# A change to a kernel

A Trainium2 kernel in raw Bass. Each change is traced through the code before it is run; then its result is given, and at the end why.

## The inputs

From the reference program:

~~~python
kernel_name = 'mk_early_fusion_embed_d1_tok_img768_r4_4c2aba'
~~~

The reference program's inputs, by name, type and shape:

~~~text
x: float32 [16, 3, 112, 112]
x_txt: int32 [16, 128]
L0_tok_W: float32 [192, 768]
L0_tok_b: float32 [192]
L0_txt_color_W: float32 [4, 64]
L0_txt_shape_W: float32 [4, 64]
L0_txt_quantity_W: float32 [4, 64]
L0_txt_special_W: float32 [6, 192]
L0_attn_w_qkv: float32 [576, 192]
L0_attn_w_out: float32 [192, 192]
L0_attn_b_out: float32 [192]
L0_ffn_w1: float32 [192, 96]
L0_ffn_b1: float32 [96]
L0_ffn_w2: float32 [96, 8]
L0_ffn_b2: float32 [8]
L0_ffn_down_w: float32 [8, 192, 256]
L0_ffn_down_b: float32 [8, 256]
L0_ffn_up_w: float32 [8, 256, 192]
L0_ffn_gamma: float32 [192]
L0_ffn_beta: float32 [192]
~~~

## The kernel

This version passes the check below. Parts that the changes do not touch are left out, as marked.

~~~python
from contextlib import ExitStack
import numpy as np
import concourse.bass as bass
from concourse import mybir
F32 = mybir.dt.float32
BF16 = mybir.dt.bfloat16
I32 = mybir.dt.int32
ALU = mybir.AluOpType
ACT = mybir.ActivationFunctionType
AX_X = mybir.AxisListType.X
B = 16
NI, NT = 49, 128
N = NI + NT
T = B * N
C = 192
CP = C // 2
H, D = 12, 16
# ... lines 18 to 21 left out
E, ED = 8, 256
LN_EPS = 1e-5
GATE_EPS = 1e-8
BLK = 472
NBLK = T // BLK
TT = 118
SUB = BLK // TT
TPAD = T + 16
QW = 192
REST = N - 128
PW = 64 + REST
UNITS = 3
PAIRS = H // 2
NPAIR = B * PAIRS
PER = 2 * PAIRS
# ... lines 37 to 45 left out
def wait(eng, sem, value):
    if not (isinstance(value, int) and value <= 0):
        eng.wait_ge(sem, value)
# ... lines 49 to 55 left out
def build(nc, a, out):
    with ExitStack() as ctx:
        def sb(name, shape, dt=F32):
            return ctx.enter_context(nc.sbuf_tensor(name, shape, dt))
        def sem(name):
            return ctx.enter_context(nc.semaphore(name))
        bank = [ctx.enter_context(nc.psum_tensor(f"bank{i}", [128, 512], F32)) for i in range(8)]
        parts_dram = nc.dram_tensor("qk_parts", (3, 2 * C, TPAD), BF16).ap()
        hT = sb("hT", [CP, 2, T])
        hn = sb("hn", [CP, 2, TPAD])
        w_tok = sb("w_tok", [128, KP, C])
        b_tok = sb("b_tok", [CP, 2])
# ... lines 68 to 76 stand in the diff
        w_o = sb("w_o", [128, GROUPS, C])
        b_o = sb("b_o", [CP, 2])
        ident = sb("ident", [128, 128])
# ... lines 80 to 87 stand in the diff
        b2 = sb("b2", [TT, E])
        earlier = sb("earlier", [TT, E, E])
        down_b = sb("down_b", [128, 2 * E])
        gamma = sb("gamma", [TT, C])
        beta = sb("beta", [TT, C])
# ... lines 93 to 99 stand in the diff
            v = area[0:shape[0], at:at + words]
            if dt is not F32:
                v = v.bitcast(dt)
            names = ["x", "y", "z"][:len(shape) - 1]
            if len(names) > 1:
                v = v.rearrange(f"p ({' '.join(names)}) -> p {' '.join(names)}",
                                **dict(zip(names[1:], shape[2:])))
            return v, at + words
# ... lines 108 to 111 left out
        for u in range(2):
            q_st[u], o = carve(area_a, o, [128, H, QW], BF16)
            k_st[u], o = carve(area_a, o, [128, H, N], BF16)
        part, o = [None] * 2, 0
        rest = [None] * 2
        for u in range(2):
            part[u], o = carve(area_b, o, [128, 9, BLK], BF16)
# ... lines 119 to 139 stand in the diff
        neg_max = [sb(f"neg_max{u}", [128, UNITS]) for u in range(2)]
        e1 = [sb(f"e1_{u}", [128, UNITS, N]) for u in range(2)]
        sum1 = [sb(f"sum1_{u}", [128, UNITS]) for u in range(2)]
        rsum1 = [sb(f"rsum1_{u}", [128, UNITS]) for u in range(2)]
        att = [sb(f"att{u}", [128, ATW]) for u in range(2)]
# ... lines 145 to 156 stand in the diff
        rank = sb("rank", [TT, NTILE, E])
        shifted = sb("shifted", [TT, NTILE, E])
        expl = sb("expl", [TT, NTILE, E])
        kept = sb("kept", [TT, NTILE, E])
        sum_k = sb("sum_k", [TT, NTILE])
        sum_e = sb("sum_e", [TT, NTILE])
        gate = sb("gate", [TT, NTILE, E])
        gate_b = sb("gate_b", [TT, SUB, E])
        stats = sb("stats", [TT, SUB, 6])
        mv = sb("mv", [TT, SUB, 2])
        rstd_y = sb("rstd_y", [TT, SUB])
        vy = sb("vy", [TT, SUB])
        patch_in, text_in, const_in = sem("patch_in"), sem("text_in"), sem("const_in")
        expert_w_in = sem("expert_w_in")
# ... lines 171 to 178 stand in the diff
        hnb_in = [sem(f"hnb_in{u}") for u in range(2)]
# ... lines 180 to 191 stand in the diff
        IMG_BLKS, IMG_N = 2, NPATCH // 2
        TXT_BLKS, TXT_B = 4, 4
        def batches_before(tokens):
            return -(-tokens // N)
        def blk(t, n, width=BLK):
            return t[:, :, bass.ds(n * BLK, width)]
        CONSTS = 25
        @block.sync
        def _(sp):
            def load(dst, src, s):
                sp.dma_start(dst, src).then_inc(s, 16)
            load(w_tok[:], a["w_tok"], patch_in)
            load(b_tok[:], a["b_tok"], patch_in)
            for k in range(KP):
                load(x_patch[:, k, :], a["x_patch"][:, k, :], patch_in)
            load(tok_i, a["tokens"].partition_broadcast(VOC), text_in)
            for i in range(4):
                load(table[16 * i:16 * i + 16, 0:64], a["color"][i, :].partition_broadcast(16), text_in)
            for i in range(16):
                load(table[4 * i:4 * i + 4, 64:128], a["shape"][i % 4, :].partition_broadcast(4), text_in)
                load(table[4 * i:4 * i + 4, 128:C], a["quantity"], text_in)
# ... lines 213 to 222 stand in the diff
            load(gamma[:], a["gamma"].partition_broadcast(TT), const_in)
            load(beta[:], a["beta"].partition_broadcast(TT), const_in)
            sp.wait_ge(preset, 1)
            for t in range(9):
                load(parts_dram[t // 3, 128 * (t % 3):128 * (t % 3) + 128, T:TPAD], zero[:], pad_stored)
            for n in range(NBLK):
                sp.wait_ge(part_c, 3 * n + 3)
# ... lines 230 to 232 left out
            sp.wait_ge(hn_done, NBLK)
            for u in range(2):
                sp.wait_ge(parts_stored[u], 48 * NBLK // 2)
            sp.wait_ge(pad_stored, 16 * 9)
            sp.wait_ge(embed_txt, 2 * TXT_BLKS)
            sp.wait_ge(embed_img, 2 * IMG_BLKS)
            def loads(it, first, last):
                for u in range(2):
                    tok = it * (2 * N) + u * N
                    wait(sp, v_mm, 2 * it + u - 1)
                    wait(sp, s_mm, PER * it + PAIRS * (u - 1))
                    load(hn_b[u][:], hn[:, :, bass.ds(tok, QW)], hnb_in[u])
                    for s in range(8):
                        rows = slice(16 * s, 16 * s + 16)
                        load(q_st[u][rows], parts_dram[Q_PART[s], 0:C, bass.ds(tok, QW)]
                             .rearrange("(h d) n -> d h n", d=D), stack_in[u])
                        load(k_st[u][rows], parts_dram[K_PART[s], C:2 * C, bass.ds(tok, N)]
                             .rearrange("(h d) n -> d h n", d=D), stack_in[u])
                if first:
# ... lines 252 to 273 stand in the diff
            mm, tp = nc.tensor.matmul, nc.tensor.transpose
            pe.wait_ge(patch_in, 16 * (2 + KP))
            for i in range(IMG_BLKS):
                for m in range(2):
                    for k in range(KP):
                        last = mm(bank[2 * i + m][0:CP, 0:IMG_N], w_tok[:, k, CP * m:CP * m + CP],
                                  x_patch[:, k, IMG_N * i:IMG_N * (i + 1)], start=(k == 0), stop=(k == KP - 1))
                    last.then_inc(embed_mm, 1)
            pe.wait_ge(text_in, 16 * (1 + 4 + 32 + 3))
            pe.wait_ge(onehot_done, 1)
            for i in range(TXT_BLKS):
                for m in range(2):
# ... lines 286 to 288 left out
                    mm(bank[4 + q % 3][0:CP, 0:512], table[:, CP * m:CP * m + CP],
                       onehot[:, 512 * i:512 * i + 512], start=True, stop=True).then_inc(embed_mm, 1)
            def norm(base, n):
                for u in range(2):
                    if base:
                        pe.wait_ge(h_added, batches_before((n + u + 1) * BLK))
# ... lines 295 to 311 stand in the diff
                    pe.wait_ge(hn_done, n + u + 1)
                    for t in range(3):
                        q = 3 * (n + u) + t
                        if q >= 3:
                            pe.wait_ge(rest_a, q - 2)
                        for c in range(2):
                            last = mm(bank[4 + t][:, 0:BLK], w_qk[:, c, 128 * t:128 * t + 128],
                                      hn[:, c, (n + u) * BLK:(n + u + 1) * BLK], start=(c == 0), stop=(c == 1))
                        last.then_inc(qk_mm, 1)
            def attention(it, first, last_it):
                def live(k, unit=1):
                    return (not first or k >= 0) and (not last_it or k < PER // unit)
                def scores(k):
# ... lines 325 to 327 left out
                    wait(pe, exp1_a, PER * it + k - 1)
# ... lines 329 to 333 left out
                    wait(pe, exp1_b, PER * it + k)
                    for e in range(2):
                        last = mm(bank[2][64 * e:64 * e + 64, 0:N], q_st[u][:, h + e, 128:QW],
                                  k_st[u][:, h + e, :], start=True, stop=True)
                    last.then_inc(s_mm, 1)
                def transposes(k):
                    pe.wait_ge(att_done, PER * it + k + 1)
                    wait(pe, exp2_done, PER * it + k)
# ... lines 342 to 348 left out
                    tp(bank[4][:, 0:128], t[:, 128:256], ident[:]).then_inc(tr_mm, 1)
                def values(k):
                    h, u, j = 2 * (k % PAIRS), k // PAIRS % 2, 2 * (k % 2)
                    pe.wait_ge(exp2_done, PER * it + k + 1)
                    if k % 2 == 0:
                        wait(pe, o_out, PER // 2 * it + k // 2)
                    if k % PAIRS == 0:
                        pe.wait_ge(v_out, 2 * it + k // PAIRS + 1)
# ... lines 357 to 359 left out
                    mm(o[:, 0:N], v_hi[u][0:REST, h // 2, :], hi[0:REST, 0:N], start=False, stop=True)
                    o = bank[5][32 * j + 32:32 * j + 64, :]
                    for dst, at in ((slice(0, 128), 128 + PW), (slice(128, N), 192)):
                        w = dst.stop - dst.start
                        mm(o[:, dst], v_lo[u][:, h + 1, :], lo[:, at:at + w], start=True, stop=False)
                        last = mm(o[:, dst], v_hi[u][64:PW, h // 2, :], hi[64:PW, dst],
                                  start=False, stop=True)
# ... lines 367 to 374 stand in the diff
                    wait(pe, h_added, 2 * it + b - 2)
                    halves = w_v[:, :, :].rearrange("p c (i e d) -> p c e i d", e=2, d=D)
                    for c in range(2):
                        mm(bank[7][:, 0:C], hn_b[u][:, c, 0:128], w_v[:, c, :], start=(c == 0), stop=(c == 1))
                    for e in range(2):
                        for c in range(2):
                            last = mm(bank[7][64 * e:64 * e + 64, C:C + CP], hn_b[u][:, c, 128:QW],
                                      halves[:, c, e], start=(c == 0), stop=(c == 1))
                    last.then_inc(v_mm, 1)
                def out_proj(b):
                    pe.wait_ge(onorm_done, PER // 2 * it + GROUPS * b + GROUPS)
                    pe.wait_ge(v_out, 2 * it + (min(b + 3, 2) if last_it else b + 3))
                    wait(pe, h_added, 2 * it + b)
                    for m in range(2):
                        for g in range(GROUPS):
                            last = mm(bank[7][0:CP, N * m:N * m + N], w_o[:, g, CP * m:CP * m + CP],
                                      o_norm[b % 2][:, g, :], start=(g == 0), stop=(g == GROUPS - 1))
                    last.then_inc(proj_mm, 1)
                for s in pair_steps(first, last_it):
                    if first and s == -2:
                        v_proj(0)
                    if live(s + 2):
                        scores(s + 2)
                    if live(s):
                        transposes(s)
                    if live(s - 1):
# ... lines 401 to 406 stand in the diff
                        out_proj((s - 10) // PAIRS)
            looped(pe, attention)
            for n in range(0, NBLK, 2):
                norm(NBLK, n)
                for u in range(2):
                    pe.wait_ge(hn_done, NBLK + n + u + 1)
                    for c in range(2):
                        last = mm(bank[4 + u][0:CP, 0:BLK], w1[:, c, :], hn[:, c, (n + u) * BLK:(n + u + 1) * BLK],
                                  start=(c == 0), stop=(c == 1))
                    last.then_inc(g1_mm, 1)
                for u in range(2):
                    pe.wait_ge(g1_done, n + u + 1)
                    wait(pe, logit_done, n + u)
                    for s in range(SUB):
                        last = mm(bank[6][0:TT, E * s:E * s + E], g1[u][:, TT * s:TT * s + TT], w2[:],
                                  start=True, stop=True)
                    last.then_inc(logit_mm, 1)
            pe.wait_ge(expert_w_in, 32)
            pe.wait_ge(logit_done, NBLK)
            def experts(i, first):
                def down(e):
                    for half in range(2):
                        q = 2 * e + half
                        if not (first and q < 4):
                            pe.wait_ge(z_done, 2 * E * i + q - 3)
                        for c in range(2):
                            last = mm(bank[q % 4][:, 0:BLK], w_down[:, c, ED * e + 128 * half:][:, 0:128],
                                      hn[:, c, bass.ds(i * BLK, BLK)], start=(c == 0), stop=(c == 1))
# ... lines 435 to 443 stand in the diff
                        for half in range(2):
                            last = mm(bank[4 + 2 * (e % 2) + s // 2][0:TT, C * (s % 2):C * (s % 2) + C],
                                      z[e % 2][:, half, TT * s:TT * s + TT], w_up[:, 2 * e + half, :],
# ... lines 447 to 460 stand in the diff
                    up(e)
            experts(0, True)
            with pe.Fori(1, NBLK, 1) as i:
                experts(i, False)
        @block.scalar
        def _(act):
            fn = nc.scalar.activation
            act.wait_ge(patch_in, 16 * (2 + KP))
            for i in range(IMG_BLKS):
                for m in range(2):
                    act.wait_ge(embed_mm, 2 * i + m + 1)
                    dst = hT[:, m, i * 8 * N:(i + 1) * 8 * N].rearrange("p (b n) -> p b n", n=N)[:, :, 0:NI]
# ... lines 473 to 485 stand in the diff
                    if n >= 2:
                        act.wait_ge(parts_stored[u], 24 * n)
                    for t in range(3):
                        q = 3 * (n + u) + t
                        act.wait_ge(qk_mm, q + 1)
                        fn(part[u][:, t, :], bank[4 + t][:, 0:BLK], ACT.Copy,
                           scale=qk_scale[:, t:t + 1]).then_inc(part_a, 1)
                        act.wait_ge(rest_a, q + 1)
                        fn(part[u][:, 3 + t, :], rest[u][:, t, :], ACT.Copy).then_inc(part_b, 1)
            def attention(it, first, last_it):
                def live(k, unit=1):
                    return (not first or k >= 0) and (not last_it or k < PER // unit)
                def exp1(k):
                    act.wait_ge(max_done, PER * it + k + 1)
                    src = [bank[k % 2][:, 0:N], bank[k % 2][:, N:2 * N], bank[2][:, 0:N]]
                    for w in (2, 0, 1):
                        ins = fn(e1[k % 2][:, w, :], src[w], ACT.Exp, bias=neg_max[k % 2][:, w:w + 1],
                                 accum_out=sum1[k % 2][:, w:w + 1])
                        if w == 2:
                            ins.then_inc(exp1_b, 1)
                    ins.then_inc(exp1_a, 1)
                def exp2(k):
                    act.wait_ge(tr_mm, PER * it + k + 1)
                    wait(act, pv_mm, PER * it + k - 1)
                    fn(p_lo[k % 2][:], bank[3][:, 0:T0W], ACT.Exp)
                    fn(p_hi[k % 2][:], bank[4][:, 0:N], ACT.Exp).then_inc(exp2_done, 1)
                def out_raw(g):
# ... lines 513 to 522 stand in the diff
                    fn(v_hi[b % 2][:, :, 0:D], bank[7][:, C:C + CP].rearrange("p (h d) -> p h d", d=D),
                       ACT.Copy).then_inc(v_out, 1)
                for s in pair_steps(first, last_it):
                    if first and s == -1:
# ... lines 527 to 534 stand in the diff
                        exp2(s - 1)
# ... lines 536 to 541 stand in the diff
                    act.wait_ge(g1_mm, n + u + 1)
                    fn(g1[u][:], bank[4 + u][0:CP, 0:BLK], ACT.Gelu, bias=b1[:]).then_inc(g1_done, 1)
            act.wait_ge(route_dve, 1)
            fn(expl[:], shifted[:], ACT.Exp).then_inc(route_exp, 1)
            def experts(i, first):
                for e in range(E):
                    for half in range(2):
                        act.wait_ge(down_mm, 2 * E * i + 2 * e + half + 1)
                        if half == 0 and not (first and e < 2):
# ... lines 551 to 562 stand in the diff
        @block.vector
# ... lines 564 to 573 stand in the diff
                .then_inc(onehot_done, 1)
            for i in range(TXT_BLKS):
                for m in range(2):
                    q = 2 * i + m
                    dve.wait_ge(embed_mm, 2 * IMG_BLKS + q + 1)
                    dst = hT[:, m, i * TXT_B * N:(i + 1) * TXT_B * N].rearrange("p (b n) -> p b n", n=N)[:, :, NI:N]
                    v.scalar_tensor_tensor(
# ... lines 581 to 599 stand in the diff
                for t in range(3):
                    dve.wait_ge(part_a, 3 * n + t + 1)
                    if n >= 2 and t == 0:
                        dve.wait_ge(part_c, 3 * (n - 1))
                    v.scalar_tensor_tensor(
# ... lines 605 to 611 stand in the diff
                def live(k, unit=1):
                    return (not first or k >= 0) and (not last_it or k < PER // unit)
                def maxima(k):
                    dve.wait_ge(s_mm, PER * it + k + 1)
# ... lines 616 to 619 left out
                def normalise(k):
                    dve.wait_ge(exp1_a, PER * it + k + 1)
                    v.reciprocal(rsum1[k % 2][:], sum1[k % 2][:]).then_inc(rsum_done, 1)
                    wait(dve, tr_mm, PER * it + k - 1)
                    dve.wait_ge(rsum_done, PER * it + k + 1)
                    for w, (at, mask) in enumerate(((0, mask_a), (AT1, mask_r), (AT2, mask_b))):
                        ins = v.scalar_tensor_tensor(
# ... lines 627 to 636 stand in the diff
                        h = hT[:, m, bass.ds(it * (2 * N) + b * N, N)]
                        ins = v.scalar_tensor_tensor(out=h, in0=bank[7][0:CP, N * m:N * m + N],
                                                     scalar=b_o[:, m:m + 1], in1=h, op0=ALU.add, op1=ALU.add)
                    ins.then_inc(h_added, 1)
# ... lines 641 to 646 stand in the diff
                        normalise(s)
                    if (s - 11) % PAIRS == 0 and live((s - 11) // PAIRS, PAIRS):
                        add_out((s - 11) // PAIRS)
            looped(dve, attention)
            def logits(n):
                dve.wait_ge(logit_mm, n + 1)
# ... lines 653 to 663 stand in the diff
            of_e = logit[:].unsqueeze(3).to_broadcast([TT, NTILE, E, E])
            of_j = logit[:].unsqueeze(2).to_broadcast([TT, NTILE, E, E])
            flat = [TT, NTILE, E * E]
# ... lines 667 to 670 left out
            v.tensor_tensor(shifted[:], logit[:], top[:].unsqueeze(2).to_broadcast([TT, NTILE, E]),
                            ALU.subtract).then_inc(route_dve, 1)
# ... lines 673 to 675 left out
            v.tensor_tensor(ge, ge, tri, ALU.mult).then_inc(fin_dve, 1)
# ... lines 677 to 679 left out
            v.tensor_reduce(rank[:], cmp_gt[:], AX_X, ALU.add).then_inc(fin_dve, 1)
            dve.wait_ge(fin_dve, 6)
            dve.wait_ge(route_exp, 1)
            v.scalar_tensor_tensor(out=kept[:].rearrange("p t e -> p (t e)"), in0=rank[:].rearrange("p t e -> p (t e)"),
                                   scalar=1.5, in1=expl[:].rearrange("p t e -> p (t e)"),
                                   op0=ALU.is_lt, op1=ALU.mult).then_inc(fin_dve, 1)
            v.tensor_reduce(sum_e[:], expl[:], AX_X, ALU.add).then_inc(fin_dve, 1)
            dve.wait_ge(fin_dve, 7)
            v.tensor_reduce(sum_k[:], kept[:], AX_X, ALU.add).then_inc(fin_dve, 1)
            dve.wait_ge(fin_dve, 9)
            v.scalar_tensor_tensor(out=sum_k[:], in0=sum_e[:], scalar=GATE_EPS, in1=sum_k[:],
                                   op0=ALU.mult, op1=ALU.add).then_inc(fin_dve, 1)
            dve.wait_ge(fin_dve, 10)
            v.reciprocal(sum_e[:], sum_k[:]).then_inc(fin_dve, 1)
            dve.wait_ge(fin_dve, 11)
            v.tensor_tensor(gate[:], kept[:], sum_e[:].unsqueeze(2).to_broadcast([TT, NTILE, E]),
                            ALU.mult).then_inc(fin_dve, 1)
# ... lines 697 to 716 stand in the diff
                    ins = v.bn_stats(stats[:, s, :], acc[:, s, :])
                ins.then_inc(fin_dve, 1)
                dve.wait_ge(fin_dve, 13 + 3 * i)
                dve.sem_inc(stats_seen, 1)
                for s in range(SUB):
                    ins = v.bn_aggr(mv[:, s, :], stats[:, s, :])
                ins.then_inc(mv_done, 1)
                dve.wait_ge(rstdy_done, i + 1)
                dve.wait_ge(mv_done, i + 1)
                for s in range(SUB):
                    ins = v.tensor_scalar(acc[:, s, :], acc[:, s, :], mv[:, s, 0:1], rstd_y[:, s:s + 1],
                                          ALU.subtract, ALU.mult)
                ins.then_inc(fin_dve, 1)
                dve.wait_ge(fin_dve, 14 + 3 * i)
# ... lines 731 to 739 stand in the diff
        @block.gpsimd
        def _(pool):
# ... lines 742 to 751 stand in the diff
                    for t in range(3):
                        pool.wait_ge(part_b, 3 * (n + u) + t + 1)
                        g.tensor_tensor(part[u][:, 6 + t, :], rest[u][:, t, :], part[u][:, 3 + t, :],
# ... lines 755 to 772 stand in the diff
                g.tensor_tensor(rstd_y[:], vy[:], neg_half[0:TT, :].to_broadcast([TT, SUB]), ALU.pow)\
                    .then_inc(rstdy_done, 1)
            experts(0, True)
            with pool.Fori(1, NBLK, 1) as i:
                experts(i, False)
def constants():
    f = np.float32
    q = np.arange(128)
    k = np.arange(N)
    def mask(rows):
        return np.where((rows % NUM)[:, None] == (k % NUM)[None, :], f(0.5), f(1.0)).astype(f)
    pos = np.arange(NT, dtype=f)[:, None]
    inv = np.exp(-(np.arange(0, C, 2, dtype=f) / f(C)) * f(np.log(10000.0))).astype(f)
    ang = (pos * inv).astype(f)
    pe = np.stack([np.sin(ang), np.cos(ang)], axis=-1).reshape(NT, C).astype(f)
    scale = np.where(np.arange(2 * C) < C, f(D) ** f(-0.5), f(1.0)).astype(f)
    e = np.arange(E)
# ... lines 790 to 797 stand in the diff
        "ident": np.eye(128, dtype=f),
# ... lines 799 to 805 stand in the diff
    import concourse.bacc as bacc
    from concourse.bass_utils import run_bass_kernel_spmd
    i = {k: np.asarray(v) for k, v in inputs.items()}
    def chunks(w):
        return w.reshape(2, CP, -1).transpose(1, 0, 2)
    w_o = np.zeros((4, 32, GROUPS, C), np.float32)
    w_o[:, :D] = i["L0_attn_w_out"].T.reshape(GROUPS, 4, D, C).transpose(1, 2, 0, 3)
# ... lines 813 to 837 left out
~~~

## The check

Each version is built for the chip and then run in the instruction-level simulator with its race detector on. The run must end, and the outputs must be finite and agree with the reference within bounds. A version can fail by a data race, a semaphore race, a deadlock, NaN or inf, wrong values, a read of memory that it has not written, or a refusal by the build. The simulator fills memory that was never written with NaN and refuses most reads of bytes that still belong to an earlier tile. The race detector takes semaphore waits and drains, with what follows from them, as order. Queue order serves between TensorE's matmuls and transposes, except in the row-tile case below; on another engine it does not order a compute instruction's write after an earlier compute instruction's read, whatever the distance. It also counts as data races, when nothing orders them, two engines on one PSUM bank and 32-partition quadrant, reads included; two matmuls from different row tiles of one tiling mode into one bank and quadrant; and two Pool instructions in which different Q7 cores both read or both write the same 16 partitions, the cores being counted from each operand's start partition. A wait on an engine's compute instruction covers its earlier compute instructions. Most reads of SBUF or PSUM bytes last written under another tensor's name are refused, padding included.

## Change 1, to the kernel above

~~~diff
--- before.py
+++ after.py
@@ -68,9 +68,9 @@
         table = sb("table", [VOC, C])
         iota = sb("iota", [VOC, 1])
         pe_sb = sb("pe_sb", [CP, 2, NT])
-        mean_w = sb("mean_w", [CP, CP])
         neg_half = sb("neg_half", [128, 1])
         eps = sb("eps", [TT, 1])
+        one = sb("one", [128, 1])
         w_qk = sb("w_qk", [CP, 2, 2 * C])
         qk_scale = sb("qk_scale", [128, 3])
         w_v = sb("w_v", [CP, 2, C])
@@ -80,8 +80,6 @@
         mask_a = sb("mask_a", [128, N])
         mask_r = sb("mask_r", [128, N])
         mask_b = sb("mask_b", [128, N])
-        sel = sb("sel", [128, 128])
-        neg_one = sb("neg_one", [128, 1])
         w1 = sb("w1", [CP, 2, CP])
         b1 = sb("b1", [CP, 1])
         w2 = sb("w2", [CP, E])
@@ -93,7 +91,7 @@
         zero = sb("zero", [128, 16], BF16)
         area_a = sb("area_a", [128, 8960])
         area_b = sb("area_b", [128, 7168])
-        area_c = sb("area_c", [128, 6080])
+        area_c = sb("area_c", [128, 7264])
         def carve(area, at, shape, dt=F32):
             n = int(np.prod(shape[1:]))
             words = n if dt is not BF16 else n // 2
@@ -119,21 +117,18 @@
             rest[u], o = carve(area_b, o, [128, 3, BLK])
         w_down, o = carve(area_b, 0, [CP, 2, E * ED])
         w_up, o = carve(area_b, o, [128, 2 * E, C])
-        xc, sq, var_eps, rstd, o = [None] * 2, [None] * 2, [None] * 2, [None] * 2, 0
-        for u in range(2):
-            xc[u], o = carve(area_c, o, [CP, 2, BLK])
-            sq[u], o = carve(area_c, o, [CP, 2, BLK])
-            var_eps[u], o = carve(area_c, o, [CP, BLK])
-            rstd[u], o = carve(area_c, o, [CP, BLK])
-        z, o = [None] * 2, 0
+        NTILE = NBLK * SUB
+        h2b, o = carve(area_a, 0, [TT, NTILE, C])
+        xn, o = carve(area_c, 0, [TT, NTILE, C])
+        z = [None] * 2
         for u in range(2):
             z[u], o = carve(area_c, o, [128, 2, BLK])
-        xb_n, o = carve(area_c, o, [CP, 2, BLK])
-        xb_h, o = carve(area_c, o, [CP, 2, BLK])
         acc, o = carve(area_c, o, [TT, SUB, C])
-        h2b, o = carve(area_c, o, [TT, SUB, C])
         y_out = sb("y_out", [TT, SUB, C])
-        h2t = sb("h2t", [TT, SUB, C])
+        n_stats = sb("n_stats", [TT, NTILE, 6])
+        n_mv = sb("n_mv", [TT, NTILE, 2])
+        n_var = sb("n_var", [TT, NTILE])
+        n_rstd = sb("n_rstd", [TT, NTILE])
         hn_b = [sb(f"hn_b{u}", [CP, 2, QW]) for u in range(2)]
         v_lo = [sb(f"v_lo{u}", [128, H, 2 * D]) for u in range(2)]
         v_hi = [sb(f"v_hi{u}", [128, PAIRS, 2 * D]) for u in range(2)]
@@ -145,12 +140,11 @@
         p_lo = [sb(f"p_lo{u}", [128, T0W]) for u in range(2)]
         p_hi = [sb(f"p_hi{u}", [128, N]) for u in range(2)]
         o_raw = [sb(f"o_raw{u}", [128, N]) for u in range(2)]
-        sum2 = sb("sum2", [128, N])
-        rsum2 = sb("rsum2", [128, N])
+        rsum2 = sb("rsum2", [128, 2, 4])
+        rsum2_rep = sb("rsum2_rep", [128, 2, 4, 2 * D])
         o_norm = [sb(f"o_norm{u}", [128, GROUPS, N]) for u in range(2)]
         g1 = [sb(f"g1_{u}", [CP, BLK]) for u in range(2)]
         logit = sb("logit", [TT, NBLK * SUB, E])
-        NTILE = NBLK * SUB
         cmp_ge = sb("cmp_ge", [TT, NTILE, E, E])
         cmp_gt = sb("cmp_gt", [TT, NTILE, E, E])
         top = sb("top", [TT, NTILE])
@@ -171,8 +165,9 @@
         preset = sem("preset")
         onehot_done, embed_mm, embed_img, embed_txt = (sem(n) for n in
             ("onehot_done", "embed_mm", "embed_img", "embed_txt"))
-        mean_mm, centred, squared, var_mm, var_out, rstd_done, hn_done = (sem(n) for n in
-            ("mean_mm", "centred", "squared", "var_mm", "var_out", "rstd_done", "hn_done"))
+        h_tp, n_stat, n_mv_done, n_var_done, n_rstd_done, xn_done, xn_tp, hn_done, h2_out, h2b_done = (
+            sem(n) for n in ("h_tp", "n_stat", "n_mv_done", "n_var_done", "n_rstd_done", "xn_done", "xn_tp",
+                             "hn_done", "h2_out", "h2b_done"))
         qk_mm, part_a, rest_a, part_b, part_c, pad_stored = (sem(n) for n in
             ("qk_mm", "part_a", "rest_a", "part_b", "part_c", "pad_stored"))
         parts_stored = [sem(f"parts_stored{u}") for u in range(2)]
@@ -180,12 +175,12 @@
         stack_in = [sem(f"stack_in{u}") for u in range(2)]
         s_mm, max_done, exp1_b, exp1_a, rsum_done, att_done, tr_mm, exp2_done, pv_mm = (sem(n) for n in
             ("s_mm", "max_done", "exp1_b", "exp1_a", "rsum_done", "att_done", "tr_mm", "exp2_done", "pv_mm"))
-        v_mm, v_out, o_out, sum2_mm, sum2_out, rsum2_done, onorm_done, proj_mm, h_added = (sem(n) for n in
-            ("v_mm", "v_out", "o_out", "sum2_mm", "sum2_out", "rsum2_done", "onorm_done", "proj_mm", "h_added"))
+        v_mm, v_out, o_out, sum2_tp, rsum2_done, rep_done, rsum2_tp, onorm_done, proj_mm, h_added = (sem(n) for n in
+            ("v_mm", "v_out", "o_out", "sum2_tp", "rsum2_done", "rep_done", "rsum2_tp", "onorm_done", "proj_mm", "h_added"))
         g1_mm, g1_done, logit_mm, logit_done, route_dve, route_exp = (sem(n) for n in
             ("g1_mm", "g1_done", "logit_mm", "logit_done", "route_dve", "route_exp"))
-        down_mm, z_done, up_mm, acc_done, xb_in, trx_mm, xn_out, h2_out, h2b_done = (sem(n) for n in
-            ("down_mm", "z_done", "up_mm", "acc_done", "xb_in", "trx_mm", "xn_out", "h2_out", "h2b_done"))
+        down_mm, z_done, up_mm, acc_done = (sem(n) for n in
+            ("down_mm", "z_done", "up_mm", "acc_done"))
         gate_cp, fin_dve, stats_seen, mv_done, vy_done, rstdy_done, y_done, y_stored = (sem(n) for n in
             ("gate_cp", "fin_dve", "stats_seen", "mv_done", "vy_done", "rstdy_done", "y_done", "y_stored"))
         block = ctx.enter_context(nc.Block())
@@ -213,10 +208,10 @@
             load(table[64:VOC, :], a["special"], text_in)
             load(iota[:], a["iota"], text_in)
             load(pe_sb[:], a["pe"], text_in)
-            for dst, name in ((mean_w, "mean_w"), (neg_half, "neg_half"), (eps, "eps"), (w_qk, "w_qk"),
+            for dst, name in ((neg_half, "neg_half"), (eps, "eps"), (w_qk, "w_qk"),
                               (qk_scale, "qk_scale"), (w_v, "w_v"), (w_o, "w_o"), (b_o, "b_o"),
                               (ident, "ident"), (mask_a, "mask_a"), (mask_b, "mask_b"), (mask_r, "mask_r"),
-                              (sel, "sel"), (neg_one, "neg_one"), (w1, "w1"),
+                              (w1, "w1"),
                               (b1, "b1"), (w2, "w2"), (earlier, "earlier"), (down_b, "down_b")):
                 load(dst[:], a[name], const_in)
             load(b2[:], a["b2"].partition_broadcast(TT), const_in)
@@ -252,22 +247,12 @@
                     load(w_down, a["w_down"], expert_w_in)
                     load(w_up, a["w_up"], expert_w_in)
             looped(sp, loads)
-            sp.wait_ge(hn_done, 2 * NBLK)
-            sp.wait_ge(logit_mm, NBLK)
-            def load_xb(i):
-                wait(sp, trx_mm, 2 * i)
-                load(xb_n, blk(hn, i), xb_in)
-                load(xb_h, blk(hT, i), xb_in)
             out_v = out.rearrange("(t p) c -> p t c", p=TT)
-            load_xb(0)
-            with sp.Fori(0, NBLK - 1, 1) as i:
-                sp.wait_ge(trx_mm, 2 * i + 2)
-                load(xb_n, blk(hn, i + 1), xb_in)
-                load(xb_h, blk(hT, i + 1), xb_in)
+            sp.wait_ge(y_done, 1)
+            sp.dma_start(out_v[:, 0:SUB, :], y_out[:]).then_inc(y_stored, 16)
+            with sp.Fori(1, NBLK, 1) as i:
                 sp.wait_ge(y_done, i + 1)
                 sp.dma_start(out_v[:, bass.ds(i * SUB, SUB), :], y_out[:]).then_inc(y_stored, 16)
-            sp.wait_ge(y_done, NBLK)
-            sp.dma_start(out_v[:, (NBLK - 1) * SUB:, :], y_out[:]).then_inc(y_stored, 16)
             sp.wait_ge(y_stored, 16 * NBLK)
         @block.tensor
         def _(pe):
@@ -295,17 +280,22 @@
                     else:
                         pe.wait_ge(embed_img, 2 * IMG_BLKS)
                         pe.wait_ge(embed_txt, 2 * TXT_BLKS)
-                    for c in range(2):
-                        last = mm(bank[u][0:CP, 0:BLK], mean_w[:], hT[:, c, (n + u) * BLK:(n + u + 1) * BLK],
-                                  start=(c == 0), stop=(c == 1))
-                    last.then_inc(mean_mm, 1)
-                for u in range(2):
-                    pe.wait_ge(squared, base + n + u + 1)
-                    for c in range(2):
-                        last = mm(bank[2 + u][0:CP, 0:BLK], mean_w[:], sq[u][:, c, :],
-                                  start=(c == 0), stop=(c == 1))
-                    last.then_inc(var_mm, 1)
-            pe.wait_ge(const_in, 16 * 22)
+                    for s in range(SUB):
+                        t = SUB * (n + u) + s
+                        for c in range(2):
+                            last = tp(bank[2 * u + s // 2][0:TT, C * (s % 2) + CP * c:][:, 0:CP],
+                                      hT[:, c, TT * t:TT * t + TT], ident[0:CP, 0:CP])
+                    last.then_inc(h_tp, 1)
+                for u in range(2):
+                    pe.wait_ge(xn_done, base + n + u + 1)
+                    if base:
+                        pe.wait_ge(h2_out, n + u + 1)
+                    for s in range(SUB):
+                        for c in range(2):
+                            last = tp(bank[2 * u + c][0:CP, TT * s:TT * s + TT],
+                                      xn[:, SUB * (n + u) + s, CP * c:CP * c + CP], ident[0:TT, 0:TT])
+                    last.then_inc(xn_tp, 1)
+            pe.wait_ge(const_in, 16 * 19)
             for n in range(0, NBLK, 2):
                 norm(0, n)
                 for u in range(2):
@@ -367,8 +357,14 @@
                     last.then_inc(pv_mm, 1)
                 def sums(g):
                     pe.wait_ge(o_out, PER // 2 * it + g + 1)
-                    wait(pe, sum2_out, PER // 2 * it + g)
-                    mm(bank[6][:, 0:N], sel[:], o_raw[g % 2][:], start=True, stop=True).then_inc(sum2_mm, 1)
+                    wait(pe, onorm_done, PER // 2 * it + g)
+                    tp(bank[6][:, 0:128], o_raw[g % 2][:, 0:128], ident[:])
+                    tp(bank[6][0:REST, 128:256], o_raw[g % 2][:, 128:N], ident[:]).then_inc(sum2_tp, 1)
+                def sums_back(g):
+                    pe.wait_ge(rep_done, PER // 2 * it + g + 1)
+                    rep = rsum2_rep[:].rearrange("p c j d -> p c (j d)")
+                    tp(bank[6][:, 256:384], rep[:, 0, :], ident[:])
+                    tp(bank[6][:, 384:384 + REST], rep[0:REST, 1, :], ident[0:REST, 0:REST]).then_inc(rsum2_tp, 1)
                 def v_proj(b):
                     u = b % 2
                     pe.wait_ge(hnb_in[u], it * 16 + 16 * (b // 2) + 16)
@@ -401,6 +397,8 @@
                         values(s - 1)
                     if s % 2 == 1 and live((s - 3) // 2, 2):
                         sums((s - 3) // 2)
+                    if s % 2 == 0 and live((s - 4) // 2, 2):
+                        sums_back((s - 4) // 2)
                     if (s + 4) % PAIRS == 0 and live((s + 4) // PAIRS, PAIRS) and (s >= 0):
                         v_proj((s + 4) // PAIRS)
                     if (s - 10) % PAIRS == 0 and live((s - 10) // PAIRS, PAIRS):
@@ -435,9 +433,6 @@
                         last.then_inc(down_mm, 1)
                 def up(e):
                     pe.wait_ge(z_done, 2 * E * i + 2 * e + 2)
-                    if e < 2:
-                        pe.wait_ge(xn_out, i + 1)
-                        pe.wait_ge(h2_out, i + 1)
                     if not (first and e < 2):
                         pe.wait_ge(acc_done, E * i + e - 1)
                     for s in range(SUB):
@@ -447,14 +442,6 @@
                                       start=(half == 0), stop=(half == 1))
                     last.then_inc(up_mm, 1)
                 down(0)
-                pe.wait_ge(xb_in, 32 * i + 32)
-                wait(pe, acc_done, E * i)
-                for k, src in enumerate((xb_n, xb_h)):
-                    for s in range(SUB):
-                        for c in range(2):
-                            last = tp(bank[4 + 2 * k + s // 2][0:TT, C * (s % 2) + CP * c:][:, 0:CP],
-                                      src[:, c, TT * s:TT * s + TT], ident[0:CP, 0:CP])
-                    last.then_inc(trx_mm, 1)
                 for e in range(E):
                     if e + 1 < E:
                         down(e + 1)
@@ -473,13 +460,19 @@
                     fn(dst, bank[2 * i + m][0:CP, 0:IMG_N].rearrange("p (b n) -> p b n", n=NI), ACT.Identity,
                        bias=b_tok[:, m:m + 1]).then_inc(embed_img, 1)
             def norm(base, n):
-                for u in range(2):
-                    act.wait_ge(centred, base + n + u + 1)
-                    fn(sq[u], xc[u], ACT.Square).then_inc(squared, 1)
-                for u in range(2):
-                    act.wait_ge(var_mm, base + n + u + 1)
-                    fn(var_eps[u], bank[2 + u][0:CP, 0:BLK], ACT.Copy, bias=LN_EPS).then_inc(var_out, 1)
-            act.wait_ge(const_in, 16 * 22)
+                if base:
+                    for u in range(2):
+                        act.wait_ge(n_stat, base + n + u + 1)
+                        for s in range(0, SUB, 2):
+                            ins = fn(h2b[:, SUB * (n + u) + s:SUB * (n + u) + s + 2, :],
+                                     bank[2 * u + s // 2][0:TT, 0:2 * C], ACT.Copy)
+                        ins.then_inc(h2_out, 1)
+                for u in range(2):
+                    act.wait_ge(xn_tp, base + n + u + 1)
+                    for c in range(2):
+                        ins = fn(hn[:, c, (n + u) * BLK:(n + u + 1) * BLK], bank[2 * u + c][0:CP, 0:BLK], ACT.Copy)
+                    ins.then_inc(hn_done, 1)
+            act.wait_ge(const_in, 16 * 19)
             for n in range(0, NBLK, 2):
                 norm(0, n)
                 for u in range(2):
@@ -513,10 +506,6 @@
                     act.wait_ge(pv_mm, PER * it + 2 * g + 2)
                     wait(act, onorm_done, PER // 2 * it + g - 1)
                     fn(o_raw[g % 2][:], bank[5][:, 0:N], ACT.Copy).then_inc(o_out, 1)
-                def sum_copy(g):
-                    act.wait_ge(sum2_mm, PER // 2 * it + g + 1)
-                    wait(act, rsum2_done, PER // 2 * it + g)
-                    fn(sum2[:], bank[6][:, 0:N], ACT.Copy).then_inc(sum2_out, 1)
                 def v_copy(b):
                     act.wait_ge(v_mm, 2 * it + b + 1)
                     fn(v_lo[b % 2][:, :, 0:D], bank[7][:, 0:C].rearrange("p (h d) -> p h d", d=D), ACT.Copy)
@@ -527,8 +516,6 @@
                         v_copy(0)
                     if s % 2 == 1 and live((s - 3) // 2, 2):
                         out_raw((s - 3) // 2)
-                    if s % 2 == 0 and live((s - 4) // 2, 2):
-                        sum_copy((s - 4) // 2)
                     if live(s + 1):
                         exp1(s + 1)
                     if live(s - 1):
@@ -536,6 +523,8 @@
                     if (s + 3) % PAIRS == 0 and live((s + 3) // PAIRS, PAIRS) and s >= 0:
                         v_copy((s + 3) // PAIRS)
             looped(act, attention)
+            for u in range(2):
+                act.wait_ge(hnb_in[u], 16 * B // 2)
             for n in range(0, NBLK, 2):
                 norm(NBLK, n)
                 for u in range(2):
@@ -551,12 +540,6 @@
                             act.wait_ge(up_mm, E * i + e - 1)
                         fn(z[e % 2][:, half, :], bank[(2 * e + half) % 4][:, 0:BLK], ACT.Gelu,
                            bias=down_b[:, 2 * e + half:2 * e + half + 1]).then_inc(z_done, 1)
-                    if e == 0:
-                        act.wait_ge(trx_mm, 2 * i + 2)
-                        wait(act, h2b_done, i)
-                        for s in range(0, SUB, 2):
-                            ins = fn(h2t[:, s:s + 2, :], bank[6 + s // 2][0:TT, 0:2 * C], ACT.Copy)
-                        ins.then_inc(h2_out, 1)
             experts(0, True)
             with act.Fori(1, NBLK, 1) as i:
                 experts(i, False)
@@ -564,10 +547,12 @@
         def _(dve):
             v = nc.vector
             v.memset(hn[:, :, T:TPAD], 0.0)
+            v.memset(one[:], 1.0)
             for u in range(2):
                 v.memset(v_lo[u][:], 1.0)
                 v.memset(v_hi[u][:], 1.0)
                 v.memset(att[u][:], 0.0)
+            v.memset(bank[6][:], 1.0)
             v.memset(zero[:], 0.0).then_inc(preset, 1)
             dve.wait_ge(text_in, 16 * (1 + 4 + 32 + 3))
             v.tensor_scalar(onehot, tok_i, float(VOC - 1), iota[:, 0:1], ALU.min, ALU.is_equal)\
@@ -581,19 +566,30 @@
                         out=dst, in0=bank[4 + q % 3][0:CP, :].rearrange("p (b n) -> p b n", n=NT),
                         scalar=float(C) ** 0.5, in1=pe_sb[:, m, :].unsqueeze(1).to_broadcast([CP, TXT_B, NT]),
                         op0=ALU.mult, op1=ALU.add).then_inc(embed_txt, 1)
-            def both(t):
-                return t.unsqueeze(1).to_broadcast([CP, 2, BLK])
-            def norm(base, n, after):
-                for u in range(2):
-                    dve.wait_ge(mean_mm, base + n + u + 1)
-                    v.tensor_tensor(xc[u], blk(hT, n + u), both(bank[u][0:CP, 0:BLK]), ALU.subtract)\
-                        .then_inc(centred, 1)
-                for u in range(2):
-                    dve.wait_ge(rstd_done, base + n + u + 1)
-                    dve.wait_ge(centred, base + n + u + 1)
-                    v.tensor_tensor(blk(hn, n + u), xc[u], both(rstd[u]), ALU.mult).then_inc(hn_done, 1)
-                    after(u)
-            dve.wait_ge(const_in, 16 * 22)
+            def norm(base, n):
+                for u in range(2):
+                    k = base + n + u + 1
+                    t0 = SUB * (n + u)
+                    dve.wait_ge(h_tp, k)
+                    for s in range(SUB):
+                        ins = v.bn_stats(n_stats[:, t0 + s, :],
+                                         bank[2 * u + s // 2][0:TT, C * (s % 2):C * (s % 2) + C])
+                    ins.then_inc(n_stat, 1)
+                    dve.wait_ge(n_stat, k)
+                    for s in range(SUB):
+                        ins = v.bn_aggr(n_mv[:, t0 + s, :], n_stats[:, t0 + s, :])
+                    ins.then_inc(n_mv_done, 1)
+                for u in range(2):
+                    k = base + n + u + 1
+                    dve.wait_ge(n_rstd_done, k)
+                    if base:
+                        dve.wait_ge(h2_out, n + u + 1)
+                    for s in range(SUB):
+                        t = SUB * (n + u) + s
+                        ins = v.tensor_scalar(xn[:, t, :], bank[2 * u + s // 2][0:TT, C * (s % 2):C * (s % 2) + C],
+                                              n_mv[:, t, 0:1], n_rstd[:, t:t + 1], ALU.subtract, ALU.mult)
+                    ins.then_inc(xn_done, 1)
+            dve.wait_ge(const_in, 16 * 19)
             dve.wait_ge(embed_img, 2 * IMG_BLKS)
             dve.wait_ge(embed_txt, 2 * TXT_BLKS)
             def split(n):
@@ -605,7 +601,7 @@
                         out=rest[n % 2][:, t, :], in0=bank[4 + t][:, 0:BLK], scalar=qk_scale[:, t:t + 1],
                         in1=part[n % 2][:, t, :], op0=ALU.mult, op1=ALU.subtract).then_inc(rest_a, 1)
             for n in range(0, NBLK, 2):
-                norm(0, n, lambda u: None)
+                norm(0, n)
                 split(n)
                 split(n + 1)
             def attention(it, first, last_it):
@@ -627,10 +623,15 @@
                             out=att[k % 2][:, at:at + N], in0=e1[k % 2][:, w, :],
                             scalar=rsum1[k % 2][:, w:w + 1], in1=mask[:], op0=ALU.mult, op1=ALU.mult)
                     ins.then_inc(att_done, 1)
+                def reciprocals(g):
+                    dve.wait_ge(sum2_tp, PER // 2 * it + g + 1)
+                    wait(dve, rep_done, PER // 2 * it + g)
+                    sums = bank[6][:, 0:256].rearrange("p (c j d) -> p c j d", c=2, j=4)[:, :, :, D]
+                    v.reciprocal(rsum2[:], sums).then_inc(rsum2_done, 1)
                 def scale_out(g):
-                    dve.wait_ge(rsum2_done, PER // 2 * it + g + 1)
+                    dve.wait_ge(rsum2_tp, PER // 2 * it + g + 1)
                     v.tensor_tensor(o_norm[g // GROUPS % 2][:, g % GROUPS, :], o_raw[g % 2][:],
-                                    rsum2[:], ALU.mult).then_inc(onorm_done, 1)
+                                    bank[6][:, 256:256 + N], ALU.mult).then_inc(onorm_done, 1)
                 def add_out(b):
                     dve.wait_ge(proj_mm, 2 * it + b + 1)
                     for m in range(2):
@@ -641,6 +642,8 @@
                 for s in pair_steps(first, last_it):
                     if s % 2 == 1 and live((s - 5) // 2, 2):
                         scale_out((s - 5) // 2)
+                    if s % 2 == 0 and live((s - 4) // 2, 2):
+                        reciprocals((s - 4) // 2)
                     if live(s + 1):
                         maxima(s + 1)
                     if live(s):
@@ -653,11 +656,8 @@
                 v.tensor_tensor(logit[:, SUB * n:SUB * n + SUB, :],
                                 bank[6][0:TT, 0:SUB * E].rearrange("p (s e) -> p s e", e=E),
                                 b2[:].unsqueeze(1).to_broadcast([TT, SUB, E]), ALU.add).then_inc(logit_done, 1)
-            for u in range(2):
-                dve.wait_ge(hnb_in[u], 16 * B // 2)
-            dve.wait_ge(h_added, B)
             for n in range(0, NBLK, 2):
-                norm(NBLK, n, lambda u: None)
+                norm(NBLK, n)
                 logits(n)
                 logits(n + 1)
             dve.wait_ge(logit_done, NBLK)
@@ -697,20 +697,16 @@
             dve.wait_ge(fin_dve, 12)
             def experts(i, first):
                 v.tensor_copy(gate_b[:], gate[:, bass.ds(i * SUB, SUB), :]).then_inc(gate_cp, 1)
-                dve.wait_ge(trx_mm, 2 * i + 1)
                 wait(dve, y_done, i)
-                for s in range(0, SUB, 2):
-                    ins = v.tensor_copy(acc[:, s:s + 2, :].rearrange("p s c -> p (s c)"), bank[4 + s // 2][0:TT, 0:2 * C])
-                ins.then_inc(xn_out, 1)
                 dve.wait_ge(gate_cp, i + 1)
-                dve.wait_ge(xn_out, i + 1)
                 for e in range(E):
                     dve.wait_ge(up_mm, E * i + e + 1)
                     wait(dve, acc_done, E * i + e)
                     for s in range(SUB):
+                        before = acc[:, s, :] if e else xn[:, bass.ds(i * SUB + s, 1), :].squeeze(1)
                         ins = v.scalar_tensor_tensor(
                             out=acc[:, s, :], in0=bank[4 + 2 * (e % 2) + s // 2][0:TT, C * (s % 2):C * (s % 2) + C],
-                            scalar=gate_b[:, s, e:e + 1], in1=acc[:, s, :], op0=ALU.mult, op1=ALU.add)
+                            scalar=gate_b[:, s, e:e + 1], in1=before, op0=ALU.mult, op1=ALU.add)
                     ins.then_inc(acc_done, 1)
                 dve.wait_ge(acc_done, E * i + E)
                 for s in range(SUB):
@@ -731,9 +727,9 @@
                 v.tensor_tensor(acc, acc, gamma[:].unsqueeze(1).to_broadcast([TT, SUB, C]), ALU.mult)\
                     .then_inc(fin_dve, 1)
                 dve.wait_ge(fin_dve, 15 + 3 * i)
-                dve.wait_ge(h2b_done, i + 1)
+                dve.wait_ge(h2b_done, 1)
                 wait(dve, y_stored, 16 * i)
-                v.tensor_tensor(y_out[:], acc, h2b, ALU.add).then_inc(y_done, 1)
+                v.tensor_tensor(y_out[:], acc, h2b[:, bass.ds(i * SUB, SUB), :], ALU.add).then_inc(y_done, 1)
             experts(0, True)
             with dve.Fori(1, NBLK, 1) as i:
                 experts(i, False)
@@ -742,10 +738,16 @@
             g = nc.gpsimd
             def norm(base, n):
                 for u in range(2):
-                    pool.wait_ge(var_out, base + n + u + 1)
-                    g.tensor_tensor(rstd[u], var_eps[u], neg_half[0:CP, :].to_broadcast([CP, BLK]), ALU.pow)\
-                        .then_inc(rstd_done, 1)
-            pool.wait_ge(const_in, 16 * 22)
+                    k = base + n + u + 1
+                    t = slice(SUB * (n + u), SUB * (n + u + 1))
+                    pool.wait_ge(n_mv_done, k)
+                    g.tensor_tensor(n_var[:, t], n_mv[:, t, 1], eps[:].to_broadcast([TT, SUB]), ALU.add)\
+                        .then_inc(n_var_done, 1)
+                    pool.wait_ge(n_var_done, k)
+                    g.tensor_tensor(n_rstd[:, t], n_var[:, t], neg_half[0:TT, :].to_broadcast([TT, SUB]), ALU.pow)\
+                        .then_inc(n_rstd_done, 1)
+            pool.wait_ge(preset, 1)
+            pool.wait_ge(const_in, 16 * 19)
             for n in range(0, NBLK, 2):
                 norm(0, n)
                 for u in range(2):
@@ -755,18 +757,19 @@
                                         ALU.subtract).then_inc(part_c, 1)
             def attention(it, first, last_it):
                 for j in range(PER // 2):
-                    pool.wait_ge(sum2_out, PER // 2 * it + j + 1)
-                    wait(pool, onorm_done, PER // 2 * it + j)
-                    g.tensor_tensor(rsum2[:], sum2[:], neg_one[:].to_broadcast([128, N]), ALU.pow)\
-                        .then_inc(rsum2_done, 1)
+                    pool.wait_ge(rsum2_done, PER // 2 * it + j + 1)
+                    wait(pool, rsum2_tp, PER // 2 * it + j)
+                    g.tensor_tensor(rsum2_rep[:].rearrange("p c j d -> p (c j) d"),
+                                    rsum2[:].rearrange("p c j -> p (c j)").unsqueeze(2).to_broadcast([128, 8, 2 * D]),
+                                    one[:].unsqueeze(2).to_broadcast([128, 8, 2 * D]), ALU.mult)\
+                        .then_inc(rep_done, 1)
             looped(pool, attention)
             for n in range(0, NBLK, 2):
                 norm(NBLK, n)
+            pool.wait_ge(h2_out, NBLK)
+            g.tensor_tensor(h2b, h2b, beta[:].unsqueeze(1).to_broadcast([TT, NTILE, C]), ALU.add)\
+                .then_inc(h2b_done, 1)
             def experts(i, first):
-                pool.wait_ge(h2_out, i + 1)
-                wait(pool, y_done, i)
-                g.tensor_tensor(h2b, h2t[:], beta[:].unsqueeze(1).to_broadcast([TT, SUB, C]), ALU.add)\
-                    .then_inc(h2b_done, 1)
                 pool.wait_ge(mv_done, i + 1)
                 g.tensor_tensor(vy[:], mv[:, :, 1], eps[:].to_broadcast([TT, SUB]), ALU.add).then_inc(vy_done, 1)
                 pool.wait_ge(vy_done, i + 1)
@@ -790,8 +793,6 @@
     return {
         "iota": np.arange(VOC, dtype=f)[:, None],
         "pe": pe.T.reshape(2, CP, NT).transpose(1, 0, 2),
-        "mean_w": np.full((CP, CP), 1.0 / C, f),
-        "neg_one": np.full((128, 1), -1.0, f),
         "eps": np.full((TT, 1), LN_EPS, f),
         "neg_half": np.full((128, 1), -0.5, f),
         "qk_scale": scale.reshape(3, 128).T,
@@ -799,7 +800,6 @@
         "mask_a": mask(q),
         "mask_b": mask(128 + q % 64),
         "mask_r": np.roll(mask(q), REST, axis=1),
-        "sel": (q[:, None] == q[None, :] // 32 * 32 + D).astype(f),
         "earlier": np.broadcast_to((e[None, :] < e[:, None]).astype(f), (TT, E, E)),
     }
 def kernel(**inputs):
~~~

### Trace

1. Hunks in order.
- SBUF names: `mean_w`, `sel`, `neg_one` go; `one` comes; `area_c` 6080 to 7264 words.
- Carves: `h2b` over `area_a`, `xn` over `area_c`, then `z`, `acc`; `xb_n`, `xb_h` go. As tensors of their own, `h2t` goes; `n_stats`, `n_mv`, `n_var`, `n_rstd` come.
- `sum2` goes; `rsum2` is [128,2,4]; `rsum2_rep` comes. Semaphores are renamed.
- SP: three fewer constants, no `load_xb`, the first store is peeled.
- PE: norm by transposes in banks 0-3; `sums`/`sums_back` in bank 6; `trx_mm` block removed.
- ACT: norm copies to `h2b` and `hn`; `sum_copy` removed; `hnb_in` waits arrive.
- DVE: memsets of `one` and bank 6; norm by `bn_stats`; `reciprocals`; `acc` starts from `xn`.
- Pool: small norm ops, replication into `rsum2_rep`, one `h2b` add of beta.

2. Sizes. N=177, T=2832, BLK=472, NBLK=6, SUB=4, NTILE=24, REST=49. `h2b` is 24*192=4608 words of 8960. In `area_c`: 4608 + 2*944 + 768 = 7264, exactly the area. `xn` is disjoint from `z` and `acc`.

3. Total space. Growth: 1+1184+144+48+24+24+8+256 = 1689 words added; 96+128+1+177+177+768 = 1347 removed; net 342 words = 1368 bytes. KP, GROUPS, ATW and T0W are in left-out lines. With the values the indices suggest (6, 3, 561, 369) the sum is near 52,645 words = 210,580 bytes, some 750 more if each tensor is padded to 32 bytes, about 211,300. The Trainium skill (SBUF) gives about 208 KiB usable, 212,992 bytes. It fits by under 2 KiB, on assumed constants; this stays the least certain item.

4. Constants. The list now has `neg_half, eps, w_qk, qk_scale, w_v, w_o, b_o, ident`, three masks, `w1, b1, w2, earlier, down_b` = 16, plus `b2, gamma, beta` = 19. All waits say `16 * 19`. The old 19+3=22 matches its wait. `CONSTS = 25` appears in no printed wait. `one` is memset by DVE before `preset`, and Pool has `pool.wait_ge(preset, 1)`.

5. First norm, n=0. PE waits for `embed_img` 4 and `embed_txt` 8, so banks 0-3 are free, and writes tiles 0-3 to banks 0,1 (`h_tp` 1), tiles 4-7 to banks 2,3 (`h_tp` 2). DVE reads banks 0,1 while PE writes 2,3: no shared bank. `bn_aggr` waits `n_stat` k; Pool waits `n_mv_done` k, then `n_var_done` k; DVE waits `n_rstd_done` k before `tensor_scalar`. Its `n_mv` scalar is covered through Pool's wait. PE waits `xn_done` 1 before it overwrites banks 0,1. ACT copies after `xn_tp`. At n=2 PE has passed `hn_done` 2, so the banks are free again. The last trip n=4 is alike.

6. Layout. Tile columns `C*(s%2)+CP*c` hold channel 96c+p; the transpose back of `xn[..., CP*c:CP*c+CP]` lands at `TT*s` of bank 2u+c, hence `hn[:, c, block]`. Four times 118 is 472 columns, within a bank. Each `bn_stats` row is one token's 192 channels. Correct.

7. Does the second norm race with attention leftovers? PE's own loop waited on `att_done` for every k (so on exp1 and maxima) and `exp2_done` for every k, freeing banks 0-3. `hT` is read after `batches_before(472(n+u+1))` additions: 3 for the first block, 16 for the last. ACT writes `h2b` over `q_st`/`k_st` only after `n_stat` 7, which follows `h_tp` 7 and all score matmuls. `h2_out` precedes both DVE's `tensor_scalar` and PE's overwrite, and ACT reads a bank only after its `n_stat`; ACT and DVE do not meet in a bank.

8. DVE lost `hnb_in` and `h_added`. The writer of `hn` is now ACT, which waits `16 * B // 2` = 128 on each `hnb_in` (8 loads each). DVE no longer reads `hT` here; PE does and waits. SP reads the `hn` padding after its `preset` wait. Closed.

9. `sums(g)`: `tp` puts 128 tokens into columns 0:128 and 49 tokens into partitions 0:49 of 128:256. The view picks column 32j+16, a sum row since `v_lo` was filled with 1.0. Partitions 49-127 at columns 128:256: written? The DVE memset does not survive, because embed and qk matmuls (`bank[4 + t][:, 0:BLK]`, t=2) overwrite it. Those cells hold finite K projections; their reciprocals reach only `rsum2_rep` rows that `rep[0:REST, 1, :]` leaves out. Written memory, and an exact zero is not expected.

10. `sums_back`: `rep[:, 0, :]` [128,128] transposed gives 1/sum at row 32j+d; 49 columns go to 384:433, and `scale_out` reads 256:433. One PSUM input beside SBUF `o_raw` is legal. The K=49 transpose is a row-0 tile; the printed row-64 tile of that height writes bank 5, not 6. Pool's operands all start at partition 0 in SBUF, so each core keeps to its partitions.

11. Bank 6 order: PE `sums` waits `onorm_done` g, DVE `reciprocals` waits `sum2_tp` g+1, Pool waits `rsum2_done`, PE `sums_back` waits `rep_done`, DVE waits `rsum2_tp`. PE and DVE never overlap. `rsum2` reuse waits `rep_done` g, `rsum2_rep` reuse waits `rsum2_tp` j, `o_raw` reuse waits `onorm_done`.

12. Can that chain block? g=0: PE `sums` at step 3, DVE reciprocals at step 4 first, PE `sums_back` at the end of step 4, DVE `scale_out` at step 5, PE `sums(1)` at step 5 end needing `onorm_done` 1. PE step 4 needs DVE and ACT step 4, SP's loads, and Pool's `rep_done` 1, which follows DVE's step 4 reciprocals. For g=5 the steps are 13, 14, 15, and `out_proj(1)` at 16 follows. No cycle. The same offsets hold in a middle iteration.

13. Experts. Banks 0-3 are free by `hn_done` 12, 4-5 by `g1_done`, 6 by `logit_done`, 7 by `h_added` 16. The removed `xn_out`/`h2_out` waits guarded the removed transposes. For i=1, e=0 PE waits `acc_done` 7, the last reader of bank 4. `acc` at e=0 is written after `y_done` i. Same-engine read of `xn`: DVE's `logit_mm` wait leads through `hn_done` and `xn_tp` back to `xn_done`. `gate_b` has `gate_cp`.

14. `h2b` add: Pool waits `h2_out` 6, six increments exist; DVE waits `h2b_done` 1. `y_out` reuse waits `y_stored` 16i; SP stores on `y_done` 1, then 2..6. `.squeeze(1)` on a one-tile dynamic slice yields [118,192]; the builder's support for it is not shown.

15. Weighing. No fault was found. The riskiest new access is the strided reciprocal read of bank 6, closed by `dve.wait_ge(sum2_tp, PER // 2 * it + g + 1)` and by the earlier full-height qk writes. Remaining doubts are the tight space and the build. The forecast is a pass.

Verdict before the run: it passes the check (chance of passing: 86 in 100).

### Result

The version passed the check.

## Why change 1 passed

A near version failed with a data race:

~~~text
PsumBankConflict: PSUM bank conflict (core 0): Activation READ(bank0) and the earlier DVE READ(bank0) both use PSUM bank 0, partitions 0-31, and nothing orders them: the earlier instruction is DVE instruction #814 and engine Activation is only synchronized with DVE instructions through #810.
Prior Instruction I-3591 : DVE BNStats out=[dt.float32@n_stats_set+6:[[144, 118], [1, 6]]] in=[dt.float32@bank0_set+192:[[512, 118], [1, 192]]] 
Current Instruction I-2699 : ACT Activation wait:S[h_tp]>=7 out=[dt.float32@area_a_set:[[8960, 118], [1, 384]]] in=[dt.float32@bank0_set:[[512, 118], [1, 384]], 0, 1, 0] func=ActivationFunctionType.Copy 
~~~

From that version to this one:

~~~diff
--- before.py
+++ after.py
@@ -71,4 +71,5 @@
         neg_half = sb("neg_half", [128, 1])
         eps = sb("eps", [TT, 1])
+        one = sb("one", [128, 1])
         w_qk = sb("w_qk", [CP, 2, 2 * C])
         qk_scale = sb("qk_scale", [128, 3])
@@ -462,5 +463,5 @@
                 if base:
                     for u in range(2):
-                        act.wait_ge(h_tp, base + n + u + 1)
+                        act.wait_ge(n_stat, base + n + u + 1)
                         for s in range(0, SUB, 2):
                             ins = fn(h2b[:, SUB * (n + u) + s:SUB * (n + u) + s + 2, :],
@@ -547,4 +548,5 @@
             v = nc.vector
             v.memset(hn[:, :, T:TPAD], 0.0)
+            v.memset(one[:], 1.0)
             for u in range(2):
                 v.memset(v_lo[u][:], 1.0)
@@ -745,4 +747,5 @@
                     g.tensor_tensor(n_rstd[:, t], n_var[:, t], neg_half[0:TT, :].to_broadcast([TT, SUB]), ALU.pow)\
                         .then_inc(n_rstd_done, 1)
+            pool.wait_ge(preset, 1)
             pool.wait_ge(const_in, 16 * 19)
             for n in range(0, NBLK, 2):
@@ -757,5 +760,7 @@
                     pool.wait_ge(rsum2_done, PER // 2 * it + j + 1)
                     wait(pool, rsum2_tp, PER // 2 * it + j)
-                    g.tensor_copy(rsum2_rep[:], rsum2[:].unsqueeze(3).to_broadcast([128, 2, 4, 2 * D]))\
+                    g.tensor_tensor(rsum2_rep[:].rearrange("p c j d -> p (c j) d"),
+                                    rsum2[:].rearrange("p c j -> p (c j)").unsqueeze(2).to_broadcast([128, 8, 2 * D]),
+                                    one[:].unsqueeze(2).to_broadcast([128, 8, 2 * D]), ALU.mult)\
                         .then_inc(rep_done, 1)
             looped(pool, attention)
~~~

The tightest place is the second norm, where two engines read the transposed `hT` tiles out of one PSUM bank. For the first block PE fills banks 0 and 1 and raises `h_tp` to 7. DVE then runs four `v.bn_stats` over them, and ACT copies the same columns into `h2b`. Here ACT first executes `act.wait_ge(n_stat, base + n + u + 1)`, that is `n_stat` at 7. `n_stat` is raised by the last of the four `bn_stats`, and a wait on a compute instruction covers the engine's earlier compute instructions. DVE's later read in `tensor_scalar` sits behind `dve.wait_ge(h2_out, n + u + 1)`, so the two engines take turns.

The near version had `act.wait_ge(h_tp, base + n + u + 1)` instead. Its message names the pair: ACT Activation I-2699 with `S[h_tp]>=7`, reading bank0, against DVE BNStats I-3591 at bank0+192, which is the second tile. ACT was ordered with DVE only through #810, while the statistic is #814.

The deciding rule is stated by the check and by the Trainium skill's page on PSUM: two engines on one bank and 32-partition quadrant must be ordered, read against read included. That page measured such pairs raising `PSUM_COLLISION` on trn2 with mostly wrong reads, so the near version's fault would likely harm a chip (not run there).

The trace in hindsight. Step 7 decided it: "ACT reads a bank only after its `n_stat`", with `h2_out` ahead of DVE's `tensor_scalar`. The near version lacked exactly the first of these two orders (its `h2_out` wait was already there), though step 15 ranked the bank 6 reciprocal read as riskier.

Recounted: 4608 + 1888 + 768 = 7264 words; 1689 - 1347 = 342 words, 1368 bytes; 16 + 3 = 19 constants.

Step 3's total rested on guessed values of KP, GROUPS, ATW and T0W; the result shows that the space suffices but not that sum. Step 12's "same offsets" in a middle iteration rested on `pair_steps` and `looped`, which are left out. The result settles step 14's doubt: `.squeeze(1)` on the dynamic slice builds.

To carry over. When a change gives a second engine a read of a PSUM bank and 32-partition quadrant that another engine already reads, check that it is ordered behind the first reader, by a wait on that reader's semaphore or on one that follows from it (such as that of a TensorE write which itself waited for the reader), and not only behind the TensorE write that both read, and that any later read by the first engine waits in turn.
